# A change to a kernel

A Trainium2 kernel in Tile for eight cores. Each change is traced through the code before it is run; then its result is given, and at the end why.

## The inputs

From the reference program:

~~~python
kernel_name = 'mk_early_fusion_d1_tok_img768_r4_a2e494'
~~~

The reference program's inputs, by name, type and shape, before any split over the cores:

~~~text
x: bfloat16 [64, 1, 96, 96]
txt: bfloat16 [64, 128, 192]
L0_tok_W: bfloat16 [192, 256]
L0_attn_ln_g: bfloat16 [192]
L0_attn_ln_b: bfloat16 [192]
L0_attn_W_qkv: bfloat16 [192, 576]
L0_attn_b_qkv: bfloat16 [576]
L0_attn_qn_g: bfloat16 [16]
L0_attn_qn_b: bfloat16 [16]
L0_attn_kn_g: bfloat16 [16]
L0_attn_kn_b: bfloat16 [16]
L0_attn_W_proj: bfloat16 [192, 192]
L0_attn_b_proj: bfloat16 [192]
L0_ffn_gumbel_weights: bfloat16 [3]
L0_ffn_n1l_g: bfloat16 [192]
L0_ffn_n1l_b: bfloat16 [192]
L0_ffn_n1s_g: bfloat16 [192]
L0_ffn_n1s_b: bfloat16 [192]
L0_ffn_w_qkv: bfloat16 [192, 576]
L0_ffn_w_proj: bfloat16 [192, 192]
L0_ffn_b_proj: bfloat16 [192]
L0_ffn_n2l_g: bfloat16 [192]
L0_ffn_n2l_b: bfloat16 [192]
L0_ffn_n2s_g: bfloat16 [192]
L0_ffn_n2s_b: bfloat16 [192]
L0_ffn_w_fc1: bfloat16 [192, 768]
L0_ffn_b_fc1: bfloat16 [768]
L0_ffn_w_fc2: bfloat16 [768, 192]
L0_ffn_b_fc2: bfloat16 [192]
~~~

## The kernel

This version passes the check below.

~~~python
from concourse import act_sets, bass, mybir
from concourse.masks import make_identity
F32 = mybir.dt.float32
BF = mybir.dt.bfloat16
ACTF = mybir.ActivationFunctionType
ALU = mybir.AluOpType
AX = mybir.AxisListType
EPS = 1e-5
STAGGER = 7
PREP_AT = 8
MLP_LAG = 0
LN_EXP_SET = [a.name for a in act_sets.SETS].index("natural_log_exp_and_others")
VEC = ["attn_ln_g", "attn_ln_b", "ffn_n1s_g", "ffn_n1s_b", "ffn_n1l_g", "ffn_n1l_b",
       "ffn_n2s_g", "ffn_n2s_b", "ffn_n2l_g", "ffn_n2l_b"]
VI = {n: i for i, n in enumerate(VEC)}
def input_shard_spec():
    return {}
def kernel(tc, ins, outs):
    nc = tc.nc
    W = lambda n: ins["L0_" + n]
    out_d = outs[0]
    pid = nc.sync.partition_id()
    import contextlib
    es = contextlib.ExitStack()
    with es:
        cp = es.enter_context(tc.sbuf_pool(name="const", bufs=1))
        wp = es.enter_context(tc.sbuf_pool(name="work", bufs=2))
        pS = es.enter_context(tc.psum_pool(name="ps", bufs=2))
        pQ = es.enter_context(tc.psum_pool(name="pq", bufs=2))
        pM = es.enter_context(tc.psum_pool(name="pm", bufs=2))
        dp = es.enter_context(tc.tile_pool(name="dram", bufs=2, space=bass.MemoryType.DRAM))
        def c(shape, dt, name):
            return cp.tile(shape, dt, name=name)
        def ps_s(dt=F32):
            return pS.tile([128, 2, 512], dt, name="s", tag="s")
        def ps_o():
            return pM.tile([128, 512], F32, name="o", tag="m")
        def ps_q(shape, dt=F32):
            return pQ.tile(shape, dt, name="q", tag="q")
        def ps_m(shape, dt=F32):
            return pM.tile(shape, dt, name="m", tag="m")
        nc.scalar.add_instruction(mybir.InstLoadActFuncSet(
            name=nc.get_next_instruction_name(), engine=mybir.EngineType.Activation, act_func_set_id=LN_EXP_SET))
        xim = [c([128, 24, 96], BF, f"xim{i}") for i in range(2)]
        txt = [c([128, 2, 192], BF, f"txt{p}") for p in range(4)]
        h0s = [c([128, 192], F32, f"h0_{p}") for p in range(4)]
        for t in h0s:
            nc.vector.memset(t[:], 0.0)
        def load_img(i):
            src = ins["x"][bass.ds(pid * 4 + (32 if i == 0 else 0), 4)].rearrange(
                "b c (nh i) w -> i (b c nh) w", i=16)
            for jj in range(8):
                nc.sync.dma_start(out=xim[i][16 * jj:16 * jj + 16, :, 0:89], in_=src[:, :, jj:jj + 89])
        def load_txt(p):
            off = 32 + 2 * p if p < 2 else 2 * (p - 2)
            src = ins["txt"][bass.ds(pid * 4 + off, 2)].rearrange("b t c -> t b c")
            nc.sync.dma_start(out=txt[p][:], in_=src)
        wt_raw = c([128, 2, 256], BF, "wt_raw")
        nc.scalar.dma_start(out=wt_raw[:, 0], in_=W("tok_W")[0:128, :])
        nc.scalar.dma_start(out=wt_raw[0:64, 1], in_=W("tok_W")[128:192, :])
        load_txt(0)
        load_img(0)
        vrow = c([16, 192], BF, "vrow")
        for n in VEC[:2]:
            nc.scalar.dma_start(out=vrow[VI[n]:VI[n] + 1, :], in_=W(n)[:].unsqueeze(0))
        wq1_raw = c([128, 2, 576], BF, "wq1_raw")
        nc.scalar.dma_start(out=wq1_raw[:, 0], in_=W("attn_W_qkv")[0:128, :])
        nc.scalar.dma_start(out=wq1_raw[0:64, 1], in_=W("attn_W_qkv")[128:192, :])
        brow = c([65, 576], BF, "brow")
        nc.scalar.dma_start(out=brow[64:65, :], in_=W("attn_b_qkv")[:].unsqueeze(0))
        qkg = c([16, 3], BF, "qkg")
        for i, n in enumerate(["attn_qn_g", "attn_qn_b", "attn_kn_g"]):
            nc.sync.dma_start(out=qkg[:, i:i + 1], in_=W(n)[:].unsqueeze(1))
        for n in VEC[2:]:
            nc.sync.dma_start(out=vrow[VI[n]:VI[n] + 1, :], in_=W(n)[:].unsqueeze(0))
        load_txt(1)
        ident = c([128, 128], BF, "ident")
        make_identity(nc, ident[:])
        wp1_raw = c([65, 3, 192], BF, "wp1_raw")
        nc.vector.memset(wp1_raw[64:65, 1:3, :], 0.0)
        nc.gpsimd.dma_start(out=wp1_raw[64:65, 0, :], in_=W("attn_b_proj")[:].unsqueeze(0))
        nc.gpsimd.dma_start(out=wp1_raw[0:64], in_=W("attn_W_proj")[:, :].rearrange("(j p) c -> p j c", p=64))
        wq2_raw = c([128, 2, 576], BF, "wq2_raw")
        nc.gpsimd.dma_start(out=wq2_raw[:, 0], in_=W("ffn_w_qkv")[0:128, :])
        nc.gpsimd.dma_start(out=wq2_raw[0:64, 1], in_=W("ffn_w_qkv")[128:192, :])
        gum = c([128, 3], BF, "gum")
        nc.gpsimd.dma_start(out=gum[:], in_=W("ffn_gumbel_weights")[:].partition_broadcast(128))
        biasr = c([1, 192], BF, "biasr")
        nc.sync.dma_start(out=biasr[:], in_=W("ffn_b_fc2")[:].unsqueeze(0))
        load_img(1)
        load_txt(2)
        load_txt(3)
        wp2_raw = c([65, 3, 192], BF, "wp2_raw")
        nc.vector.memset(wp2_raw[64:65, 1:3, :], 0.0)
        nc.sync.dma_start(out=wp2_raw[64:65, 0, :], in_=W("ffn_b_proj")[:].unsqueeze(0))
        nc.sync.dma_start(out=wp2_raw[0:64], in_=W("ffn_w_proj")[:, :].rearrange("(j p) c -> p j c", p=64))
        w1_raw = c([128, 2, 768], BF, "w1_raw")
        nc.sync.dma_start(out=w1_raw[:, 0], in_=W("ffn_w_fc1")[0:128, :])
        nc.sync.dma_start(out=w1_raw[0:64, 1], in_=W("ffn_w_fc1")[128:192, :])
        w2_raw = c([128, 6, 192], BF, "w2_raw")
        nc.sync.dma_start(out=w2_raw[:], in_=W("ffn_w_fc2")[:, :].rearrange("(k p) c -> p k c", p=128))
        b1row = c([6, 128], BF, "b1row")
        nc.sync.dma_start(out=b1row[:], in_=W("ffn_b_fc1")[:].rearrange("(k p) -> k p", p=128))
        epsb = c([128, 1], F32, "epsb")
        nc.vector.memset(epsb[:], EPS)
        ones = c([1, 128], BF, "ones")
        nc.vector.memset(ones[:], 1.0)
        qh = [c([128, 24, 32], BF, f"qh{i}") for i in range(4)]
        for t in qh:
            nc.vector.memset(t[:], 0.0)
        Vt = [c([128, 3, 12, 32], BF, f"V{p}") for p in range(4)]
        for t in Vt:
            nc.vector.memset(t[:, :, :, 16:32], 0.0)
            nc.vector.memset(t[:, :, 0, 16:17], 1.0)
        OH = c([128, 6, 32], BF, "OH")
        nc.gpsimd.memset(OH[:], 0.0)
        nc.gpsimd.memset(OH[:, 0, 6:32], 1.0)
        for r in range(6):
            nc.gpsimd.memset(OH[:, r, r:r + 1], 1.0)
        OHT = c([128, 3, 32], BF, "OHT")
        nc.gpsimd.memset(OHT[:], 0.0)
        for j in range(3):
            nc.gpsimd.memset(OHT[0:36, j, j:j + 1], 1.0)
            nc.gpsimd.memset(OHT[64:100, j, j + 3:j + 4], 1.0)
        perm = c([65, 128], BF, "perm")
        nc.vector.memset(perm[:], 0.0)
        nc.vector.tensor_copy(perm[0:64].rearrange("p (g d) -> p g d", g=4)[:, :, 0:16],
                              ident[0:64, 0:64].rearrange("p (g d) -> p g d", g=4))
        nc.vector.memset(perm[64:65, 16:17], 1.0)
        rep = c([16, 128], BF, "rep")
        nc.vector.memset(rep[:], 0.0)
        for g in range(4):
            nc.vector.tensor_copy(rep[:, 32 * g:32 * g + 16], ident[0:16, 0:16])
        osb = [c([128, 3, 192], BF, f"osb{p}") for p in range(4)]
        for t in osb:
            nc.gpsimd.memset(t[:, 2, :], 0.0)
        wT = c([128, 2, 192], BF, "wT")
        wt_p = c([128, 2, 256], BF, "wt_p")
        for z, n in ((0, 128), (1, 64)):
            for k in range(2):
                nc.vector.tensor_copy(wt_p[0:n, z, 128 * k:128 * k + 128].rearrange("o (j i) -> o j i", j=8),
                                      wt_raw[0:n, z, :].rearrange("o (i k j) -> o k j i", k=2, j=8)[:, k])
        for k in range(2):
            t = ps_m([128, 192], BF)
            nc.tensor.transpose(t[:, 0:128], wt_p[:, 0, 128 * k:128 * k + 128], ident[:])
            nc.tensor.transpose(t[:, 128:192], wt_p[0:64, 1, 128 * k:128 * k + 128], ident[0:64, 0:64])
            nc.vector.tensor_copy(wT[:, k, :], t[:])
        vcol = c([128, 2, 10], BF, "vcol")
        def vec_cols(n0, n1):
            t = ps_m([128, 2, 16], BF)
            n = n1
            nc.tensor.transpose(t[:, 0, 0:n], vrow[0:n, 0:128], ident[0:n, 0:n])
            nc.tensor.transpose(t[0:64, 1, 0:n], vrow[0:n, 128:192], ident[0:n, 0:n])
            nc.vector.tensor_copy(vcol[:, 0, n0:n1], t[:, 0, n0:n1])
            nc.vector.tensor_copy(vcol[0:64, 1, n0:n1], t[0:64, 1, n0:n1])
        vec_cols(0, 2)
        WA = c([128, 2, 576], BF, "WA")
        def center(dst, src, rows, nm):
            r0, r1 = rows
            mean = wp.tile([128, 24], F32, name="cmean", tag="cmean")
            sv = src[r0:r1, 0:384].rearrange("p (h d) -> p h d", d=16)
            nc.vector.tensor_reduce(mean[r0:r1, :], sv, axis=AX.X, op=ALU.add)
            nc.vector.tensor_scalar(mean[r0:r1, :], mean[r0:r1, :], 1.0 / 16, None, op0=ALU.mult)
            nc.vector.tensor_tensor(
                dst[r0:r1, 0:384].rearrange("p (h d) -> p h d", d=16), sv,
                mean[r0:r1, :].unsqueeze(2).to_broadcast([r1 - r0, 24, 16]), ALU.subtract)
            nc.vector.tensor_copy(dst[r0:r1, 384:576], src[r0:r1, 384:576])
        for k, kk in ((0, 128), (1, 64)):
            wg = wp.tile([128, 576], F32, name="wg", tag="wg", bufs=1)
            nc.vector.tensor_scalar(wg[0:kk, :], wq1_raw[0:kk, k, :], vcol[0:kk, k, 0:1], None, op0=ALU.mult)
            center(WA[:, k, :], wg, (0, kk), f"w{k}")
        bps = ps_s()
        for n0, n1, b in ((0, 512, 0), (512, 576, 1)):
            nc.tensor.matmul(bps[64:65, b, 0:n1 - n0], lhsT=vcol[:, 0, 1:2], rhs=wq1_raw[:, 0, n0:n1], start=True, stop=False)
            nc.tensor.matmul(bps[64:65, b, 0:n1 - n0], lhsT=vcol[0:64, 1, 1:2], rhs=wq1_raw[0:64, 1, n0:n1], start=False, stop=True)
        bsum = c([65, 576], F32, "bsum")
        nc.vector.tensor_tensor(bsum[64:65, 0:512], bps[64:65, 0, :], brow[64:65, 0:512], ALU.add)
        nc.vector.tensor_tensor(bsum[64:65, 512:576], bps[64:65, 1, 0:64], brow[64:65, 512:576], ALU.add)
        center(WA[:, 1, :], bsum, (64, 65), "b")
        qk_ps = ps_m([128, 4])
        nc.tensor.matmul(qk_ps[:, 0:3], lhsT=rep[:], rhs=qkg[:], start=True, stop=True)
        qaff = c([128, 5], F32, "qaff")
        nc.vector.tensor_copy(qaff[:, 0:3], qk_ps[:, 0:3])
        nc.vector.tensor_scalar(qaff[:, 3:5], qaff[:, 0:2], qaff[:, 2:3], 0.25, op0=ALU.mult, op1=ALU.mult)
        def proj_w(raw, dst):
            t = ps_s()
            nc.tensor.matmul(t[:, 0, 0:384], lhsT=perm[:], rhs=raw[:, 0:2, :].rearrange("p j c -> p (j c)"), start=True, stop=True)
            nc.tensor.matmul(t[:, 1, 0:192], lhsT=perm[:], rhs=raw[:, 2, :], start=True, stop=True)
            nc.scalar.copy(dst[:, 0:2, :].rearrange("p j c -> p (j c)"), t[:, 0, 0:384])
            nc.scalar.copy(dst[:, 2, :], t[:, 1, 0:192])
        Wp1 = c([128, 3, 192], BF, "Wp1")
        xh_i = [0]
        lnb = c([128, 2], F32, "lnb")
        nc.vector.memset(lnb[:, 0:1], EPS * EPS)
        nc.vector.memset(lnb[:, 1:2], EPS)
        def rstd_of(mv, double, nm):
            l = wp.tile([128, 3], F32, name="l" + nm, tag="l" + nm)
            r = wp.tile([128, 3], F32, name="r" + nm, tag="r" + nm, bufs=4)
            i = 0 if double else 1
            nc.scalar.activation(l[:], mv[:, :, 1], ACTF.Ln, bias=lnb[:, i:i + 1], scale=(1.0 + EPS) if double else 1.0)
            nc.scalar.activation(r[:], l[:], ACTF.Exp, scale=-0.5)
            return r
        def layernorm(srcs, xT, x2, double):
            mv = wp.tile([128, 3, 2], F32, name="mv", tag="mv", bufs=4)
            st = wp.tile([128, 3, 6], F32, name="st", tag="st", bufs=4)
            for t in range(3):
                nc.vector.bn_stats(st[:, t, :], srcs[t])
            for t in range(3):
                nc.vector.bn_aggr(mv[:, t, :], st[:, t, :])
            nm = wp.tile([128, 3], F32, name="nm", tag="nm", bufs=4)
            nc.vector.tensor_scalar(nm[:], mv[:, :, 0], -1.0, None, op0=ALU.mult)
            rs = rstd_of(mv, double, "s")
            if x2 is not None:
                rs1 = rstd_of(mv, False, "s1")
            yield
            x = wp.tile([128, 3, 256], BF, name="xh", tag="xh", bufs=3)
            nc.gpsimd.memset(x[:, :, 193:256], 0.0)
            nc.gpsimd.memset(x[:, :, 192:193], 1.0)
            for t in range(3):
                nc.gpsimd.tensor_scalar(x[:, t, 0:192], srcs[t], nm[:, t:t + 1], rs[:, t:t + 1], op0=ALU.add, op1=ALU.mult)
            yield
            if x2 is not None:
                for t in range(3):
                    nc.gpsimd.tensor_scalar(x2[:, t, :], srcs[t], nm[:, t:t + 1], rs1[:, t:t + 1], op0=ALU.add, op1=ALU.mult)
            for t in range(3):
                tp = ps_m([128, 2, 128], BF)
                for k in range(2):
                    nc.tensor.transpose(tp[:, k, :], x[:, t, k * 128:(k + 1) * 128], ident[:])
                nc.vector.tensor_copy(xT[:, :, t * 128:(t + 1) * 128], tp[:])
            yield
        qh_i = [0]
        def new_xT():
            return wp.tile([128, 2, 384], BF, name="xT", tag="xT", bufs=4)
        def stage_A(p, st):
            hp = ps_m([128, 192])
            h0 = h0s[p]
            for a in range(2):
                b0 = (2 * (p % 2) + a) * 6
                for k in range(2):
                    c0 = b0 * 96 + 8 * k
                    lw = xim[p // 2].rearrange("p n w -> p (n w)")[:, c0:c0 + 561:16]
                    nc.tensor.matmul(hp[64 * a:64 * a + 36, :], lhsT=lw, rhs=wT[:, k, :], start=(k == 0), stop=(k == 1))
                nc.vector.tensor_copy(h0[64 * a:64 * a + 36, :], hp[64 * a:64 * a + 36, :])
            yield
            srcs = [txt[p][:, 0, :], txt[p][:, 1, :], h0[:, :]]
            xT = new_xT()
            yield from layernorm(srcs, xT, None, True)
            ssq = wp.tile([128, 3, 24], F32, name="ssq", tag="ssq", bufs=4)
            lnv = wp.tile([128, 3, 24], F32, name="lnv", tag="lnv", bufs=4)
            rst = wp.tile([128, 3, 24], F32, name="rst", tag="rst", bufs=4)
            qT = wp.tile([128, 3, 328], BF, name="qT", tag="qT", bufs=3)
            kT = wp.tile([128, 3, 328], BF, name="kT", tag="kT", bufs=3)
            for t in range(3):
                yield "acq"
                qk = ps_q([128, 384])
                for k, kk in ((0, 128), (1, 65)):
                    nc.tensor.matmul(qk[:], lhsT=xT[0:kk, k, t * 128:(t + 1) * 128], rhs=WA[0:kk, k, 0:384], start=(k == 0), stop=(k == 1))
                qkv = qk.rearrange("p (h d) -> p h d", d=16)
                sq = wp.tile([128, 24, 16], BF, name="sq", tag="sq")
                nc.scalar.activation(sq[:], qkv, ACTF.Square)
                nc.vector.tensor_reduce(ssq[:, t, :], sq[:], axis=AX.X, op=ALU.add)
                value(p, xT, WA[:, :, 384:576], t)
                yield
                nc.scalar.activation(lnv[:, t, :], ssq[:, t, :], ACTF.Ln, bias=epsb[:], scale=1.0 / 16)
                nc.scalar.activation(rst[:, t, :], lnv[:, t, :], ACTF.Exp, scale=-0.5)
                yield
                q_ = qh[qh_i[0] % 4]
                qh_i[0] += 1
                nc.vector.tensor_tensor(q_[:, :, 0:16], qkv, rst[:, t, :].unsqueeze(2).to_broadcast([128, 24, 16]), ALU.mult)
                yield "rel"
                tp = ps_m([128, 6, 128], BF)
                for i in range(6):
                    nc.tensor.transpose(tp[:, i, :], q_[:, 4 * i:4 * i + 4, :].rearrange("p h d -> p (h d)"), ident[:])
                if t < 2:
                    qd, kd = qT[:, :, 164 * t:164 * t + 128], kT[:, :, 164 * t:164 * t + 128]
                    qs, ks = tp[:, 0:3, :], tp[:, 3:6, :]
                else:
                    qd, kd = [z.rearrange("p j (a n) -> p j a n", a=2)[:, :, :, 128:164] for z in (qT, kT)]
                    qs, ks = [tp[:, 3 * z:3 * z + 3, :].rearrange("p j (a n) -> p j a n", a=2)[:, :, :, 0:36] for z in range(2)]
                nc.vector.tensor_scalar(qd, qs, qaff[:, 3:4], qaff[:, 4:5], op0=ALU.mult, op1=ALU.add)
                nc.scalar.copy(kd, ks)
                yield
            st.update(srcs=srcs, qT=qT, kT=kT)
        def value(p, xT, w, t):
            vp = ps_m([128, 192])
            for k, kk in ((0, 128), (1, 65)):
                nc.tensor.matmul(vp[:], lhsT=xT[0:kk, k, t * 128:(t + 1) * 128], rhs=w[0:kk, k, :], start=(k == 0), stop=(k == 1))
            nc.vector.tensor_copy(Vt[p][:, t, :, 0:16], vp.rearrange("p (h d) -> p h d", d=16))
        def attention(p, st):
            qT, kT = st["qT"], st["kT"]
            big = wp.tile([128, 6, 2, 328], BF, name="big", tag="big", bufs=4)
            bigf = big.rearrange("p k i n -> p (k i n)").rearrange("p (a g n) -> p a g n", a=2, g=4)
            Pm = [bigf[:, 0], bigf[:, 1]]
            for a in range(2):
                P = Pm[a]
                for u in range(2):
                    s = ps_s()
                    for j in range(3):
                        for gg in range(2):
                            g = 2 * u + gg
                            nc.tensor.matmul(s[:, gg, j * 164:(j + 1) * 164],
                                             lhsT=kT[32 * g:32 * g + 16, j, 164 * a:164 * a + 128],
                                             rhs=qT[32 * g:32 * g + 16, j, 164 * a:164 * a + 164],
                                             start=(j == 0), stop=(j == 2), skip_group_check=True)
                    nc.scalar.activation(P[:, 2 * u:2 * u + 2, :], s[:, :, 0:492], ACTF.Exp)
                    yield
            Pt = wp.tile([128, 4, 492], BF, name="Pt", tag="Pt", bufs=3)
            for u in range(2):
                s = ps_s()
                for j in range(3):
                    for a in range(2):
                        m = 64 if a == 0 else 36
                        for gg in range(2):
                            g = 2 * u + gg
                            nc.tensor.matmul(s[64 * a:64 * a + m, gg, j * 164:(j + 1) * 164],
                                             lhsT=kT[32 * g:32 * g + 16, j, 164 * a + 128:164 * a + 128 + m],
                                             rhs=qT[32 * g:32 * g + 16, j, 164 * a:164 * a + 164],
                                             start=(j == 0), stop=(j == 2), skip_group_check=True)
                nc.scalar.activation(Pt[0:100, 2 * u:2 * u + 2, :], s[0:100, :, 0:492], ACTF.Exp)
                yield
            D = ps_o()
            for r in range(6):
                a, j = divmod(r, 3)
                for g in range(4):
                    nc.tensor.matmul(D[32 * g:32 * g + 32, 0:164], lhsT=OH[:, r, :], rhs=Pm[a][:, g, j * 164:(j + 1) * 164],
                                     start=(r == 0), stop=False, skip_group_check=True, tile_position=(0, 32 * g))
            for j in range(3):
                for g in range(4):
                    nc.tensor.matmul(D[32 * g:32 * g + 32, 0:164], lhsT=OHT[0:100, j, :], rhs=Pt[0:100, g, j * 164:(j + 1) * 164],
                                     start=False, stop=(j == 2), skip_group_check=True, tile_position=(0, 32 * g))
            ld = wp.tile([128, 164], F32, name="ld", tag="ld", bufs=3)
            rd = wp.tile([128, 164], BF, name="rd", tag="rd", bufs=3)
            nc.scalar.activation(ld[:], D[:, 0:164], ACTF.Ln)
            nc.scalar.activation(rd[:], ld[:], ACTF.Exp, scale=-1.0)
            R = wp.tile([128, 6, 164], BF, name="RD", tag="RD", bufs=2)
            rdd = dp.tile([4, 32, 164], BF, name="rdd", tag="rdd")
            nc.sync.dma_start(out=rdd.rearrange("g r n -> (g r) n"), in_=rd[:])
            nc.sync.dma_start(out=R[:], in_=rdd[:, 0:6, :].rearrange("g r n -> g (r n)").unsqueeze(1).to_broadcast([4, 32, 984]))
            for _ in range(4):
                yield "lag"
            OT = wp.tile([128, 3, 328], BF, name="OT", tag="OT", bufs=2)
            for a in range(2):
                O = ps_o()
                for j in range(3):
                    for g in range(4):
                        h = 4 * j + g
                        nc.tensor.matmul(O[32 * g:32 * g + 32, j * 164:(j + 1) * 164], lhsT=Vt[p][:, a, h, :], rhs=Pm[a][:, g, j * 164:(j + 1) * 164],
                                         start=(j == 0), stop=False, skip_group_check=True, tile_position=(0, 32 * g))
                for j in range(3):
                    for g in range(4):
                        h = 4 * j + g
                        nc.tensor.matmul(O[32 * g:32 * g + 32, j * 164:(j + 1) * 164], lhsT=Vt[p][64 * a:64 * a + 36, 2, h, :], rhs=Pt[64 * a:64 * a + 36, g, j * 164:(j + 1) * 164],
                                         start=False, stop=(j == 2), skip_group_check=True, tile_position=(64 * a, 32 * g))
                nc.vector.tensor_tensor(OT[:, :, 164 * a:164 * a + 164], O[:, 0:492].rearrange("p (j n) -> p j n", j=3),
                                        R[:, 3 * a:3 * a + 3, :], ALU.mult)
                yield
            st["OT"] = OT
        def proj(st, w, resid, dst):
            OT = st["OT"]
            for t in range(3):
                y = ps_m([128, 192])
                if t < 2:
                    parts = ((0, 128, 164 * t, 128),)
                else:
                    parts = ((0, 64, 128, 64), (64, 100, 292, 36))
                for r0, r1, c0, m in parts:
                    for j in range(3):
                        nc.tensor.matmul(y[r0:r1, :], lhsT=OT[:, j, c0:c0 + m], rhs=w[:, j, :], start=(j == 0), stop=(j == 2))
                n = 128 if t < 2 else 100
                nc.vector.tensor_tensor(dst[0:n, t, :], y[0:n, :], resid[t][0:n], ALU.add)
            yield
        h1s = [c([128, 3, 192], F32, f"h1_{p}") for p in range(4)]
        for t in h1s:
            nc.gpsimd.memset(t[96:128, 2, :], 0.0)
        def stage_C(p, st):
            h1 = h1s[p]
            grp = 0 if p < 2 else 1
            xT = new_xT()
            x2 = wp.tile([128, 3, 192], F32, name="x2", tag="x2", bufs=4)
            yield from layernorm([h1[:, t, :] for t in range(3)], xT, x2, True)
            qT = wp.tile([128, 3, 328], BF, name="qT", tag="qT", bufs=3)
            kT = wp.tile([128, 3, 328], BF, name="kT", tag="kT", bufs=3)
            for j in range(3):
                for dst, w in ((qT, Wq2[grp]), (kT, Wk2[grp])):
                    s = ps_m([128, 2, 164])
                    first = True
                    for k, kk in ((0, 128), (1, 65)):
                        lw = w[0:kk, k, j * 128:(j + 1) * 128]
                        nc.tensor.matmul(s[:, :, 0:128], lhsT=lw, rhs=xT[0:kk, k, 0:256], start=first, stop=(k == 1), skip_group_check=True)
                        nc.tensor.matmul(s[:, :, 128:164], lhsT=lw, rhs=xT[0:kk, k, 256:384].rearrange("p (a n) -> p a n", a=2)[:, :, 0:36],
                                         start=False, stop=(k == 1), skip_group_check=True)
                        first = False
                    if dst is qT:
                        nc.vector.tensor_copy(dst[:, j, :], s.rearrange("p a n -> p (a n)"))
                    else:
                        nc.scalar.copy(dst[:, j, :], s.rearrange("p a n -> p (a n)"))
                value(p, xT, Wv2[grp], j)
                yield
            st.update(x2=x2, qT=qT, kT=kT)
        xTE = [c([128, 2, 384], BF, f"xTE{p}") for p in range(4)]
        def stage_E1(p, st):
            y2 = st["x2"]
            nc.gpsimd.tensor_tensor(h1s[p][:], h1s[p][:], y2[:], ALU.add)
            yield from layernorm([y2[:, t, :] for t in range(3)], xTE[p], None, False)
        def mlp(grp):
            ps = (0, 1) if grp == 0 else (2, 3)
            xTs = [xTE[p] for p in ps]
            variants = [(0, ((0, 128), (1, 64)), 192), (1, ((0, 96),), 96), (2, ((0, 64),), 64)] if grp == 0 else [(0, ((0, 128), (1, 64)), 192)]
            hT = []
            for v, ks, wd in variants:
                h = wp.tile([128, 6, 2, 328], BF, name="big", tag="big", bufs=4)
                hT.append(h)
                for kh in range(6):
                    s = ps_s()
                    for i in range(2):
                        first = True
                        for k, kk in ks:
                            lw = W1[grp][0:kk, k, kh * 128:(kh + 1) * 128]
                            nc.tensor.matmul(s[:, i, 0:256], lhsT=lw, rhs=xTs[i][0:kk, k, 0:256], start=first, stop=False, skip_group_check=True)
                            nc.tensor.matmul(s[:, i, 256:328].rearrange("p (a n) -> p a n", a=2), lhsT=lw,
                                             rhs=xTs[i][0:kk, k, 256:384].rearrange("p (a n) -> p a n", a=2)[:, :, 0:36],
                                             start=False, stop=True, skip_group_check=True)
                            first = False
                    col = v if grp == 0 else 3
                    nc.scalar.activation(h[:, kh, :, :], s[:, :, 0:328], ACTF.Gelu, bias=b1c[:, kh, col:col + 1])
                    yield
            yield
            for i, p in enumerate(ps):
                for t in range(3):
                    y = ps_m([128, 192])
                    parts = ((0, 128, 128 * t, 128),) if t < 2 else ((0, 64, 256, 64), (64, 100, 292, 36))
                    for r0, r1, c0, m in parts:
                        first = True
                        for v, ks, wd in variants:
                            w = W2s[v] if grp == 0 else w2_raw
                            for kh in range(6):
                                nc.tensor.matmul(y[r0:r1, 0:wd], lhsT=hT[v][:, kh, i, c0:c0 + m], rhs=w[:, kh, 0:wd], start=first, stop=False, skip_group_check=True)
                                first = False
                        nc.tensor.matmul(y[r0:r1, :], lhsT=ones[:, 0:m], rhs=b2r[:, grp, :], start=False, stop=True, skip_group_check=True)
                    n = 128 if t < 2 else 100
                    nc.vector.tensor_tensor(osb[p][0:n, t, :], y[0:n, :], h1s[p][0:n, t, :], ALU.add)
                    yield
                sends.append(p)
        sends = []
        def send(p):
            ev = wp.tile([128, 8, 576], BF, name="ev", tag="ev")
            with tc.collective(replica_groups=[list(range(8))], shared_outs=[ev[:]], sems=1) as cc:
                (recv,) = cc.sems
                inc = 16
                cc.remote_dma_broadcast_einops(ev[:], osb[p].rearrange("p t c -> p (t c)"), remote_sem=recv, repeat="R p f -> S p R f")
                cc.wait_inc(recv, inc, acquire=[ev[:]])
            lo = 32 if p < 2 else 0
            view = out_d[lo:lo + 32].rearrange("(r f) t c -> f t r c", f=4)
            for a in range(2):
                f = 2 * (p % 2) + a
                nc.sync.dma_start(out=view[f, 36:164], in_=ev[:, :, a * 192:(a + 1) * 192])
                nc.sync.dma_start(out=view[f, 0:36], in_=ev[64 * a:64 * a + 36, :, 384:576])
        Wq2, Wk2, Wv2, W1 = [], [], [], []
        def prep2():
            vec_cols(2, 10)
            for grp, nm in ((0, "n1s"), (1, "n1l")):
                ig, ib = VI[f"ffn_{nm}_g"], VI[f"ffn_{nm}_b"]
                wq, wk, wv = c([128, 2, 384], BF, f"wq2_{grp}"), c([128, 2, 384], BF, f"wk2_{grp}"), c([128, 2, 192], BF, f"wv2_{grp}")
                nc.gpsimd.memset(wq[:], 0.0)
                nc.gpsimd.memset(wk[:], 0.0)
                for k, kk in ((0, 128), (1, 64)):
                    for dst, o, sc in ((wq, 0, 0.25), (wk, 192, 1.0)):
                        nc.gpsimd.tensor_scalar(dst[0:kk, k, :].rearrange("p (h d) -> p h d", d=32)[:, :, 0:16],
                                                wq2_raw[0:kk, k, o:o + 192].rearrange("p (h d) -> p h d", d=16),
                                                vcol[0:kk, k, ig:ig + 1], sc, op0=ALU.mult, op1=ALU.mult)
                    nc.gpsimd.tensor_scalar(wv[0:kk, k, :], wq2_raw[0:kk, k, 384:576], vcol[0:kk, k, ig:ig + 1], 1.0, op0=ALU.mult, op1=ALU.mult)
                bps = ps_s()
                for o, b in ((0, 0), (384, 1)):
                    nc.tensor.matmul(bps[64:65, b, 0:192], lhsT=vcol[:, 0, ib:ib + 1], rhs=wq2_raw[:, 0, o:o + 192], start=True, stop=False)
                    nc.tensor.matmul(bps[64:65, b, 0:192], lhsT=vcol[0:64, 1, ib:ib + 1], rhs=wq2_raw[0:64, 1, o:o + 192], start=False, stop=True)
                nc.vector.tensor_scalar(wq[64:65, 1, :].rearrange("p (h d) -> p h d", d=32)[:, :, 0:16],
                                        bps[64:65, 0, 0:192].rearrange("p (h d) -> p h d", d=16), 0.25, None, op0=ALU.mult)
                nc.vector.tensor_copy(wv[64:65, 1, :], bps[64:65, 1, 0:192])
                Wq2.append(wq); Wk2.append(wk); Wv2.append(wv)
                yield
        gf = c([128, 3], F32, "gf")
        WpL, WpS = c([128, 3, 192], BF, "WpL"), c([128, 3, 192], BF, "WpS")
        b2r = c([1, 2, 192], BF, "b2r")
        b1c = c([128, 6, 4], F32, "b1c")
        W2s = []
        def mask_row(dst, src, n):
            nc.gpsimd.tensor_scalar(dst[:, 0:64], src[:, 0:64], gf[0:n, 2:3], 1.0, op0=ALU.mult, op1=ALU.mult)
            nc.gpsimd.tensor_scalar(dst[:, 64:96], src[:, 64:96], gf[0:n, 1:2], 1.0, op0=ALU.mult, op1=ALU.mult)
            nc.gpsimd.tensor_scalar(dst[:, 96:192], src[:, 96:192], gf[0:n, 0:1], 1.0, op0=ALU.mult, op1=ALU.mult)
        def prep3():
            nc.gpsimd.tensor_copy(gf[:, 0:1], gum[:, 0:1])
            nc.gpsimd.tensor_tensor(gf[:, 1:2], gf[:, 0:1], gum[:, 1:2], ALU.add)
            nc.gpsimd.tensor_tensor(gf[:, 2:3], gf[:, 1:2], gum[:, 2:3], ALU.add)
            proj_w(wp2_raw, WpL)
            yield
            mask_row(WpS[:, 0, :], WpL[:, 0, :], 128)
            nc.gpsimd.tensor_scalar(WpS[:, 1, :], WpL[:, 1, :], gf[:, 0:1], 1.0, op0=ALU.mult, op1=ALU.mult)
            nc.gpsimd.tensor_scalar(WpS[0:64, 1, 0:96], WpL[0:64, 1, 0:96], gf[0:64, 1:2], 1.0, op0=ALU.mult, op1=ALU.mult)
            nc.gpsimd.tensor_scalar(WpS[:, 2, :], WpL[:, 2, :], gf[:, 0:1], 1.0, op0=ALU.mult, op1=ALU.mult)
            mask_row(b2r[:, 0, :], biasr[:], 1)
            nc.gpsimd.tensor_copy(b2r[:, 1, :], biasr[:])
            yield
        def prep4():
            for grp, nm in ((0, "n2s"), (1, "n2l")):
                ig = VI[f"ffn_{nm}_g"]
                w = c([128, 2, 768], BF, f"w1_{grp}")
                for k, kk in ((0, 128), (1, 64)):
                    nc.gpsimd.tensor_scalar(w[0:kk, k, :], w1_raw[0:kk, k, :], vcol[0:kk, k, ig:ig + 1], 1.0, op0=ALU.mult, op1=ALU.mult)
                W1.append(w)
                yield
            B4 = c([128, 2, 4], BF, "B4")
            isb, ilb = VI["ffn_n2s_b"], VI["ffn_n2l_b"]
            nc.gpsimd.memset(B4[:], 0.0)
            nc.gpsimd.tensor_copy(B4[:, 0, 0:1], vcol[:, 0, isb:isb + 1])
            nc.gpsimd.tensor_copy(B4[0:64, 1, 0:1], vcol[0:64, 1, isb:isb + 1])
            nc.gpsimd.tensor_copy(B4[0:96, 0, 1:2], vcol[0:96, 0, isb:isb + 1])
            nc.gpsimd.tensor_copy(B4[0:64, 0, 2:3], vcol[0:64, 0, isb:isb + 1])
            nc.gpsimd.tensor_copy(B4[:, 0, 3:4], vcol[:, 0, ilb:ilb + 1])
            nc.gpsimd.tensor_copy(B4[0:64, 1, 3:4], vcol[0:64, 1, ilb:ilb + 1])
            t = ps_m([128, 16], BF)
            nc.tensor.transpose(t[:, 0:6], b1row[:], ident[0:6, 0:6])
            b1t = c([128, 6], F32, "b1t")
            nc.vector.tensor_copy(b1t[:], t[:, 0:6])
            bp = ps_m([128, 6, 4])
            for kh in range(6):
                nc.tensor.matmul(bp[:, kh, :], lhsT=w1_raw[:, 0, kh * 128:(kh + 1) * 128], rhs=B4[:, 0, :], start=True, stop=False)
                nc.tensor.matmul(bp[:, kh, :], lhsT=w1_raw[0:64, 1, kh * 128:(kh + 1) * 128], rhs=B4[0:64, 1, :], start=False, stop=True)
            nc.vector.tensor_tensor(b1c[:], bp[:], b1t[:].unsqueeze(2).to_broadcast([128, 6, 4]), ALU.add)
            for v, wd in ((0, 192), (1, 96), (2, 64)):
                w = c([128, 6, wd], BF, f"w2s_{v}")
                nc.gpsimd.tensor_scalar(w[:], w2_raw[:, :, 0:wd], gum[:, v:v + 1], 1.0, op0=ALU.mult, op1=ALU.mult)
                W2s.append(w)
                yield
        def pair(p):
            st = {}
            grp = 0 if p < 2 else 1
            yield from stage_A(p, st)
            yield from attention(p, st)
            yield from proj(st, Wp1, st["srcs"], h1s[p])
            yield from stage_C(p, st)
            yield from attention(p, st)
            x2 = st["x2"]
            yield from proj(st, WpS if grp == 0 else WpL, [x2[:, t, :] for t in range(3)], x2)
            yield from stage_E1(p, st)
        def preps():
            proj_w(wp1_raw, Wp1)
            yield
            yield from prep2()
            yield from prep3()
            yield from prep4()
        ET = mybir.EngineType
        with tc.manual_schedule(engines={ET.PE, ET.Activation, ET.DVE, ET.Pool, ET.SP}):
            streams = [[pair(p), 0, STAGGER * p] for p in range(4)]
            streams.insert(1, [preps(), 0, PREP_AT])
            tokens = 2
            waiting = set()
            tick = 0
            live = list(streams)
            while live:
                for sm in list(live):
                    if tick < sm[2]:
                        continue
                    if id(sm) in waiting:
                        if tokens == 0:
                            continue
                        waiting.discard(id(sm))
                        tokens -= 1
                    try:
                        r = next(sm[0])
                    except StopIteration:
                        live.remove(sm)
                        continue
                    if r == "acq":
                        waiting.add(id(sm))
                    elif r == "rel":
                        tokens += 1
                tick += 1
            live = [mlp(0), mlp(1)]
            while live:
                for g in list(live):
                    if g is not live[0] and tick < MLP_LAG:
                        continue
                    try:
                        next(g)
                    except StopIteration:
                        live.remove(g)
                tick += 1
        for p in sends:
            send(p)
~~~

## The check

Each version is built for the chip and then run in the instruction-level simulator with its race detector on. The run must end, and the outputs must be finite and agree with the reference within bounds. A version can fail by a data race, a semaphore race, a deadlock, NaN or inf, wrong values, a read of memory that it has not written, or a refusal by the build. The simulator fills memory that was never written with NaN and refuses most reads of bytes that still belong to an earlier tile. Tile gives a tile its slot at its first write; tiles of one tag take their slots in the order in which the code first writes them, while other ready work may be reordered; a deadlock over slots is found when the kernel is built.

## Change 1, to the kernel above

~~~diff
--- before.py
+++ after.py
@@ -6,7 +6,7 @@
 ALU = mybir.AluOpType
 AX = mybir.AxisListType
 EPS = 1e-5
-STAGGER = 7
+STAGGER = 3
 PREP_AT = 8
 MLP_LAG = 0
 LN_EXP_SET = [a.name for a in act_sets.SETS].index("natural_log_exp_and_others")
~~~

### Trace

1. The diff has one hunk. `STAGGER = 7` becomes `STAGGER = 3`. It is read only in `streams = [[pair(p), 0, STAGGER * p] for p in range(4)]`, so the pairs start at ticks 0, 3, 6, 9 instead of 0, 7, 14, 21. No shape changes. What moves is the code order in which the streams first write tiles of shared tags, such as `xT` (4 bufs), `xh` (3), `qT`/`kT` (3), `Pt` (3), `RD` (2), `OT` (2), `big` (4), and the PSUM tags.

2. Resumptions of one pair, numbered as calls:
   - Call 1 is `hp`, calls 2 to 4 are the layernorm (`xT` is written in call 4), and call 5 reaches `yield "acq"`.
   - Each `t` then takes four working calls: 6 (`qk`, `sq`, `value`), 7 (`lnv`, `rst`), 8 (`q_`, then `"rel"`), 9 (transposes, `qd` and `kd` writes). Call 10 is the next `"acq"`.
   - So `qT` is written in calls 9, 14 and 19. Scores run in calls 20 to 25, the last read of `qT`/`kT` being in call 25.
   - `RD` is first written in call 26, the O products are calls 30 and 31, and stage C writes its own `qT` in call 36.

3. Old numbers, as a base: pair 0 reads its `qT` last at tick 24, and pair 3 first writes its own at 21 + 8 = 29 before any token delay. Three slots suffice there. Pair 0's stage C writes the fifth tile near tick 35, after pair 1's last read near 31.

4. Does the token limit keep the new order safe? `tokens = 2`, stream order p0, preps, p1, p2, p3:
   - p0 takes at 5, releases at 7, writes `qT` at 8; takes at 10, releases at 12, writes at 13; asks at 14.
   - p1 asks at 7, takes at 8, releases at 10, writes `qT` at 11; takes at 13, releases at 15.
   - p2 asks at 10, takes at 11 (p0 holds the other), releases at 13, first writes `qT` at 14.
   - p3 asks at 13. At 14 only p1 holds a token, so p3 takes the second.
   - At 15 p0 is visited with `tokens == 0` and skipped; p1 releases later in that tick. At 16 p0 takes its third token, and p3 releases.
   - At 17 p3 runs call 9. p0 runs only call 17.

   The tokens bound the `q` PSUM tag, not `qT`.

5. At tick 17 p3 executes `nc.vector.tensor_scalar(qd, qs, ...)` and `nc.scalar.copy(kd, ks)` on its own new `qT` and `kT`. These are the fourth tiles of tags declared with `bufs=3`; the first three belong to p0, p1 and p2. Is any of them finished by then? p0 still has its third write in call 19, tick 19, and its score reads in calls 20 to 25, ticks 20 to 25. p1 and p2 are further behind. None is free.

6. Can the fourth write simply stall until p0 ends? The block is `tc.manual_schedule` over PE, Activation, DVE, Pool and SP, so these engines keep code order. p3's `qd` write holds the DVE queue until p0's `qT` slot is released. That release needs p0's `qd` write for `t = 2`, issued on DVE at tick 19, behind the stalled instruction. p0's `q_` multiply at tick 18 is also on DVE behind it. The Trainium skill's PSUM page calls the VectorE and ScalarE queues strict FIFO, so nothing passes the stalled entry.

7. The same circle closes on ScalarE: p3's `kd` copy waits for p0's `kT`, whose `t = 2` copy is queued after it. It does not depend on exact timing, as the order within each queue is fixed by the code.

8. Remaining places. `xT` has 4 bufs and four stage A tiles before any stage C one, so it fits. `mv`, `st`, `nm`, `ssq`, `lnv` and `rst` have 4 and fit likewise. `xh` is written in call 3 and read in call 4; three slots cover that. Preps still start at tick 8, so `Wp1` is written and `Wq2` filled well before p0's calls 32 and 36. No list is indexed empty, and nothing grows in bytes.

9. Weighing: accesses stay tracked, so no race or stale read comes out of the shift. The `qT`/`kT` slot cycle is certain on every run, and a cycle over slots is found at the build, before any value exists. The forecast is a deadlock.

Verdict before the run: it deadlocks (chance of passing: 3 in 100).

### Result

The version deadlocked.

~~~text
concourse.bass_interp.DeadlockException: Deadlock detected!
Tile q_770 (needed by I-771, InstMatmult from kernel.py::257) is waiting for a slot of tag 'q' (without tag= or offset=, a tile's tag is its name) of pool 'pq' (bufs=2); all of that tag's slots are held by q_724, q_750.
Tile qT_667 (needed by I-767, InstTensorScalarPtr from kernel.py::280) is waiting for a slot of tag 'qT' (without tag= or offset=, a tile's tag is its name) of pool 'work' (bufs=3); all of that tag's slots are held by qT_383, qT_441, qT_564.
If the tiles on a line above must be live at the same time, raise bufs= for their tag or give some of them another tag.
Core 0, ins I-768, InstTensorCopy from kernel.py::281 deadlocked waiting for instruction I-767, InstTensorScalarPtr from kernel.py::280 to complete in instruction I-768
Core 0, ins I-769, InstTensorTensor from kernel.py::269 deadlocked waiting for instruction I-767, InstTensorScalarPtr from kernel.py::280 to start in instruction I-769
Core 0, ins I-772, InstMatmult from kernel.py::257 deadlocked waiting for instruction I-771, InstMatmult from kernel.py::257 to start in instruction I-772
Core 0, ins I-774, InstActivation from kernel.py::260 deadlocked waiting for instruction I-772, InstMatmult from kernel.py::257 to complete in instruction I-774
Core 0, ins I-774, InstActivation from kernel.py::260 deadlocked waiting for instruction I-768, InstTensorCopy from kernel.py::281 to start in instruction I-774
Core 0, ins I-775, InstTensorReduce from kernel.py::261 deadlocked waiting for instruction I-774, InstActivation from kernel.py::260 to complete in instruction I-775
Core 0, ins I-775, InstTensorReduce from kernel.py::261 deadlocked waiting for instruction I-769, InstTensorTensor from kernel.py::269 to start in instruction I-775
Core 0, ins I-777, InstMatmult from kernel.py::287 deadlocked waiting for instruction I-772, InstMatmult from kernel.py::257 to start in instruction I-777
[cut]
~~~

## Trying a fix

Steps 5 and 6 found it: qT_667 at kernel.py::280 is the fourth `qT`, while qT_383, qT_441 and qT_564 hold all `bufs=3`. This repair supplies fourth `qT` and `kT` slots, paid for in SBUF by `xh`, `ld` and `rd`, whose uses are short.

~~~diff
--- before.py
+++ after.py
@@ -214,5 +214,5 @@
                 rs1 = rstd_of(mv, False, "s1")
             yield
-            x = wp.tile([128, 3, 256], BF, name="xh", tag="xh", bufs=3)
+            x = wp.tile([128, 3, 256], BF, name="xh", tag="xh", bufs=1)
             nc.gpsimd.memset(x[:, :, 193:256], 0.0)
             nc.gpsimd.memset(x[:, :, 192:193], 1.0)
@@ -249,6 +249,6 @@
             lnv = wp.tile([128, 3, 24], F32, name="lnv", tag="lnv", bufs=4)
             rst = wp.tile([128, 3, 24], F32, name="rst", tag="rst", bufs=4)
-            qT = wp.tile([128, 3, 328], BF, name="qT", tag="qT", bufs=3)
-            kT = wp.tile([128, 3, 328], BF, name="kT", tag="kT", bufs=3)
+            qT = wp.tile([128, 3, 328], BF, name="qT", tag="qT", bufs=4)
+            kT = wp.tile([128, 3, 328], BF, name="kT", tag="kT", bufs=4)
             for t in range(3):
                 yield "acq"
@@ -329,6 +329,6 @@
                     nc.tensor.matmul(D[32 * g:32 * g + 32, 0:164], lhsT=OHT[0:100, j, :], rhs=Pt[0:100, g, j * 164:(j + 1) * 164],
                                      start=False, stop=(j == 2), skip_group_check=True, tile_position=(0, 32 * g))
-            ld = wp.tile([128, 164], F32, name="ld", tag="ld", bufs=3)
-            rd = wp.tile([128, 164], BF, name="rd", tag="rd", bufs=3)
+            ld = wp.tile([128, 164], F32, name="ld", tag="ld", bufs=2)
+            rd = wp.tile([128, 164], BF, name="rd", tag="rd", bufs=2)
             nc.scalar.activation(ld[:], D[:, 0:164], ACTF.Ln)
             nc.scalar.activation(rd[:], ld[:], ACTF.Exp, scale=-1.0)
@@ -379,6 +379,6 @@
             x2 = wp.tile([128, 3, 192], F32, name="x2", tag="x2", bufs=4)
             yield from layernorm([h1[:, t, :] for t in range(3)], xT, x2, True)
-            qT = wp.tile([128, 3, 328], BF, name="qT", tag="qT", bufs=3)
-            kT = wp.tile([128, 3, 328], BF, name="kT", tag="kT", bufs=3)
+            qT = wp.tile([128, 3, 328], BF, name="qT", tag="qT", bufs=4)
+            kT = wp.tile([128, 3, 328], BF, name="kT", tag="kT", bufs=4)
             for j in range(3):
                 for dst, w in ((qT, Wq2[grp]), (kT, Wk2[grp])):
~~~

Pair 0 reads its first `qT` last at tick 25 and needs a fifth tile only at 36. `Pt` and `RD` are reused at 32, after pair 0's last reads at 31. Two more slots add 3936 bytes; two `xh` slots return 3072, `ld` 656 and `rd` 328, so the total does not grow. The one `xh` slot is the new risk, but the pairs' intervals for it, such as ticks 2 to 3 and 5 to 6, never overlap. Chance of passing: 92 in 100.

The patched version passed the check.

The run confirms that with four `qT` and `kT` slots the build ends and the check passes at `STAGGER = 3`; the patched version was not run on a chip. It cures the fault and keeps the change. It gives up possible overlap between layernorms through `xh`, and between softmax denominators through `ld` and `rd`. No run tested those cuts or the `kT` hunks alone, so the need for either is not proven.

## Why change 1 failed

The rule is that a tile beyond its tag's `bufs` needs some holder whose remaining uses can all finish without the waiting write. If a use of every holder sits behind that write on the same engine, or depends on an instruction that does, no slot is ever released. It follows from `bufs=3` together with the manual order of `tc.manual_schedule`, and the message bears it out. Before the change `STAGGER = 7` protected these lines: pair 3 first wrote after pair 0's last read.

On a chip. The build stops while the instructions are being ordered, so no program exists and nothing reaches a chip.

The trace in hindsight. Steps 4 to 6 decided it, and they hold: the recount gives the same ticks, and the message shows the predicted order on DVE.

Step 7's second circle, over `kT`, is sound by the code but not confirmed: the printed part of the message lists no `kT` tile, and the patched version raised both tags together. The `q` wait in the message is absent from the trace; it is a consequence, as a held `q` tile is read by an instruction behind the blocked write. Step 6's appeal to the FIFO queues is secondary, because `tc.manual_schedule` fixes the order in the build. The run of the patched version showed no second fault.

To carry over. When a change shifts the start ticks of interleaved streams under `tc.manual_schedule`, count for each tag which stream first writes tile bufs+1, and check that some holder's remaining uses can all finish without that write. A last use earlier in code order is enough; a later one is a deadlock only if it sits behind the write on its engine or depends on an instruction held up by the write.
